# A change to a kernel

A Trainium2 kernel in raw Bass for eight cores. Each change is traced through the code before it is run; then its result is given, and at the end why.

## The inputs

From the reference program:

~~~python
kernel_name = 'mk_adj_preln_d4_adj_r2_6d0a5b'
~~~

The reference program's inputs, by name, type and shape, before any split over the cores:

~~~text
x: float32 [16, 512, 128]
adj: float32 [512, 512]
L0_gnn_W1: float32 [256, 128]
L0_gnn_b1: float32 [256]
L0_gnn_g1: float32 [256]
L0_gnn_be1: float32 [256]
L0_gnn_W2: float32 [128, 256]
L0_gnn_b2: float32 [128]
L0_gnn_g2: float32 [128]
L0_gnn_be2: float32 [128]
L1_gnn_Wg0: float32 [128, 128]
L1_gnn_bg0: float32 [128]
L1_gnn_Wg1: float32 [128, 128]
L1_gnn_bg1: float32 [128]
L1_gnn_Wih: float32 [4, 512, 128]
L1_gnn_Whh: float32 [4, 512, 128]
L1_gnn_bih: float32 [4, 512]
L1_gnn_bhh: float32 [4, 512]
L2_gnn_w1_loop: float32 [128, 128]
L2_gnn_w1_neigh: float32 [128, 128]
L2_gnn_b1: float32 [128]
L2_gnn_w2_loop: float32 [128, 128]
L2_gnn_w2_neigh: float32 [128, 128]
L2_gnn_b2: float32 [128]
L3_gnn_Wc: float32 [128, 128]
L3_gnn_bc: float32 [128]
L3_gnn_g1: float32 [128]
L3_gnn_be1: float32 [128]
L3_gnn_Wq: float32 [128, 128]
L3_gnn_Wk: float32 [128, 128]
L3_gnn_Wv: float32 [128, 128]
L3_gnn_Wo: float32 [128, 128]
L3_gnn_bo: float32 [128]
L3_gnn_g2: float32 [128]
L3_gnn_be2: float32 [128]
L3_gnn_W1: float32 [128, 256]
L3_gnn_b1: float32 [256]
L3_gnn_W2: float32 [256, 128]
L3_gnn_b2: float32 [128]
L3_gnn_g3: float32 [128]
L3_gnn_be3: float32 [128]
~~~

## The kernel

This version passes the check below. Parts that the changes do not touch are left out, as marked.

~~~python
import concourse.bass as bass
from concourse import mybir
from contextlib import ExitStack
P = 128
F32 = mybir.dt.float32
F32R = mybir.dt.float32r
ALU = mybir.AluOpType
ACT = mybir.ActivationFunctionType
X_AXIS = mybir.AxisListType.X
CORES = 8
GRAPHS, NODES, D = 16, 512, 128
OWN = GRAPHS // CORES
NT = NODES // P
HID = 256
HEADS, HD = 4, 32
EPS = 1e-5
SCALE = 1.0 / (HD ** 0.5)
SQUARINGS = 11
# ... lines 19 to 27 left out
for _name, _n in (("ident", 1), ("L0_W1", 2), ("L0_W2", 2),
# ... lines 29 to 34 left out
PAIRS = GRAPHS // 2
LN_TILES = [2 * NT] * PAIRS + [NT] * (4 * OWN) + [1] * (NT * OWN) + [NT] * OWN
LN_AT = [sum(LN_TILES[:j]) for j in range(len(LN_TILES))]
LN_L1, LN_L2, LN_L3 = PAIRS, PAIRS + OWN, PAIRS + 2 * OWN
LN_X1, LN_X2, LN_OUT = PAIRS + 3 * OWN, PAIRS + 4 * OWN, PAIRS + (4 + NT) * OWN
SECOND = list(range(OWN, GRAPHS)) + list(range(OWN))
S_SLOT, RMAX_SLOT, PA_SLOT = 2, 6, 10
CELLS = [(p, s) for p in range(1, 5) for s in range(p)]
GATES = [(0, 2, 3) if s == 0 else (0, 2, 1, 3) for _, s in CELLS]
LOADS = [(0, (gate,)) for gate in GATES[0]]
for _n in range(1, len(CELLS)):
    LOADS += [(_n, (0, 2)), (_n, (3,) if CELLS[_n][1] == 0 else (1, 3))]
# ... lines 47 to 57 stand in the diff
STACK = len(PRODUCTS) * HD
UNSTACKED = 4
PT_TURNS = 4
KEPT_BY_DVE = [q for q in range(TURNS) if q % 2 == 1]
def build(nc, d, out):
    with ExitStack() as ctx:
        v, a, g, t = nc.vector, nc.scalar, nc.gpsimd, nc.tensor
        def sb(name, shape, dt=F32, where=ctx):
            return where.enter_context(nc.sbuf_tensor(name, shape, dt))
        def sem(name):
            return ctx.enter_context(nc.semaphore(name))
        PS = ctx.enter_context(nc.psum_tensor("PS", [P, 8, NODES], F32))
        def bank(i):
            return PS[:, i, :]
        def bank_tiles(i):
            return PS[:, i, :].rearrange("p (t d) -> p t d", t=NT)
        W = sb("W", [P, NBLOCKS, P])
# ... lines 75 to 77 left out
        ones = sb("ones", [P, P])
        MHALF = sb("MHALF", [P, 2 * NT])
        X = sb("X", [P, OWN, NT, D])
        adjT = sb("adjT", [P, NT, NODES])
# ... lines 82 to 110 left out
        hn = sb("hn", [P, 2, NT, D])
# ... lines 112 to 114 left out
        rowsum, colsum, deg, dinv, rabs, any_, applied, eig_vec, trace_parts = (tiny[:, NT * i:NT * i + NT] for i in range(9))
        rmax, shift, rshift, trace, inv_trace, norm_scale, lam = (tiny[:, 9 * NT + i:9 * NT + i + 1] for i in range(7))
        den, num = (tiny[:, 9 * NT + 7 + i:9 * NT + 8 + i] for i in range(2))
        row_sums = tiny[:, 9 * NT + 9:9 * NT + 9 + NT]
# ... lines 119 to 134 left out
        with ExitStack() as late:
# ... lines 136 to 142 left out
            GA = sb("GA", [P, OWN, 4, NODES], where=late)
# ... lines 144 to 149 left out
        vec_row = GA[:, 1, 3, :]
# ... lines 151 to 153 left out
        SUM = sb("SUM", [P, TILES, HEADS])
# ... lines 155 to 180 left out
        ident = W[:, 0, :]
# ... lines 182 to 189 left out
        def row4(name):
            return row(name).unsqueeze(1).to_broadcast([P, NT, D])
        def tiles(ap):
# ... lines 193 to 199 left out
        ln_stats, ln_moments, ln_var, ln_rstd, ln_scale, ln_bias = (sem(f"ln_{n}") for n in ("stats", "moments", "var", "rstd", "scale", "bias"))
# ... lines 201 to 205 left out
        e_done, e_act, e_dve, e_trace, e_sum, e_total, e_scale, e_start, e_vec, e_row, e_den = (
            sem(f"eig_{n}") for n in ("done", "act", "dve", "trace", "sum", "total", "scale", "start", "vec", "row", "den"))
        stacked = [[sem(f"stacked{k}_{pair}") for pair in range(HEADS // 2)] for k in range(OWN)]
        nd_ok, nd_ps, two_ok, lamI_ok = (sem(n) for n in ("nd_ok", "nd_ps", "two_ok", "lamI_ok"))
# ... lines 210 to 221 left out
        f_hT, f_hF, f_half, f_c1, f_h1, f_z, f_zh, f_zl, f_c2, f_o = (
            sem(f"f_{n}") for n in ("hT", "hF", "half", "c1", "h1", "z", "zh", "zl", "c2", "o"))
# ... lines 224 to 236 left out
        def dve_moments(dve, j, src):
# ... lines 238 to 247 left out
            v.tensor_scalar(NMEAN[:, at], MV[:, at, 0], -1.0, None, ALU.mult).then_inc(ln_var, 1)
# ... lines 249 to 251 left out
        def pool_scales(pool, j):
            pool.wait_ge(ln_rstd, j + 1)
            if j < PAIRS:
                both = ln_of(RSTD, j).rearrange("p (b t) -> p b t", b=2)
                g.tensor_tensor(both, both, dinv.unsqueeze(1).to_broadcast([P, 2, NT]), ALU.mult).then_inc(ln_scale, 1)
                pool.wait_ge(ln_scale, j + 1)
            g.tensor_tensor(ln_of(NBIAS, j), ln_of(NMEAN, j), ln_of(RSTD, j), ALU.mult).then_inc(ln_bias, 1)
# ... lines 259 to 261 left out
        def act_norm_relu(act, j, first, b, dst):
            act.wait_ge(ln_bias, j + 1)
            for i in range(NT):
                last = a.activation(dst[:, i, :], x_rows(b)[:, i, :], ACT.Relu, bias=ln_of(NBIAS, j, first + i), scale=ln_of(RSTD, j, first + i))
                if j >= PAIRS and i % 2 == 1:
                    last.then_inc(own_norm, 1)
            return last
# ... lines 269 to 282 left out
        def transposes(ps, blocks):
            for i, x in enumerate(blocks):
                last = t.transpose(ps[:, i, :], x, ident)
            return last
        EIG = (6, 7)
        def eig_src(s):
            return PA if s % 2 == 0 else PB
        def eig_dst(s):
            return PB if s % 2 == 0 else PA
# ... lines 292 to 295 left out
        def act_kept(n):
            return sum(x in BLOCKS_BY_ACT for x in range(n))
        def wait_kept(eng, n):
            if act_kept(n):
                eng.wait_ge(e_act, act_kept(n))
            if n - act_kept(n):
                eng.wait_ge(e_dve, n - act_kept(n))
        def pe_half(pe, n, half):
            s, r = n // NT, n % NT
            if half == 0:
# ... lines 306 to 309 left out
                elif r >= 2:
                    if n - 2 in BLOCKS_BY_ACT:
                        pe.wait_ge(e_act, act_kept(n - 1))
                    else:
                        pe.wait_ge(e_dve, n - 1 - act_kept(n - 1))
                elif s in NORMED:
                    pe.wait_ge(e_total, NORMED.index(s) + 1)
            for m in (2 * half, 2 * half + 1):
                last = t.matmul(bank(EIG[n % 2]), eig_src(s)[:, m, r * P:(r + 1) * P], eig_src(s)[:, m, :], start=m == 0, stop=m == NT - 1)
            if half == 1:
                last.then_inc(e_done, 1)
        def pe_block(pe, n):
            pe_half(pe, n, 0)
            pe_half(pe, n, 1)
        def pe_blocks(pe, blocks):
            for n in range(*blocks):
                pe_block(pe, n)
        def pe_norm(pe, s):
            pe.wait_ge(e_trace, NORMED.index(s) + 1)
            wait_kept(pe, NT * s)
            t.matmul(bank(EIG[1])[:, 0:NT], ones[:], trace_parts, start=True, stop=True).then_inc(e_sum, 1)
        def act_block(act, n):
            s, r = n // NT, n % NT
            if s in NORMED:
# ... lines 334 to 340 stand in the diff
            for n in range(*blocks):
                if n in BLOCKS_BY_ACT:
                    act_block(act, n)
        def dve_trace(dve, s):
            wait_kept(dve, NT * s)
            for m in range(NT):
                last = v.scalar_tensor_tensor(trace_rows[:, m, :], eig_src(s)[:, m, m * P:(m + 1) * P].bitcast(F32), 1.0, ident,
                                              ALU.mult, ALU.mult, accum_out=trace_parts[:, m:m + 1])
            last.then_inc(e_trace, 1)
        def dve_scale(dve, s):
            i = NORMED.index(s)
            dve.wait_ge(e_sum, i + 1)
            v.reduce_sum(trace, bank(EIG[1])[:, 0:NT], X_AXIS).then_inc(e_total, 1)
# ... lines 354 to 356 left out
            v.scalar_tensor_tensor(norm_scale, inv_trace, 512.0, inv_trace, ALU.mult, ALU.mult).then_inc(e_scale, 1)
        def dve_block(dve, n):
            s, r = n // NT, n % NT
            if s in NORMED:
                dve.wait_ge(e_scale, 2 * NORMED.index(s) + 2)
            dve.wait_ge(e_done, n + 1)
            if s in NORMED:
                v.tensor_scalar(eig_dst(s)[:, r, :], bank(EIG[n % 2]), norm_scale, None, ALU.mult).then_inc(e_dve, 1)
            else:
                v.tensor_copy(eig_dst(s)[:, r, :], bank(EIG[n % 2])).then_inc(e_dve, 1)
        def dve_blocks(dve, blocks):
            for n in range(*blocks):
                if n not in BLOCKS_BY_ACT:
                    dve_block(dve, n)
# ... lines 371 to 376 left out
        with nc.Block() as block:
            @block.sync
            def _(sp):
                def x_load(j):
                    sp.dma_start(X[:] if j == 0 else XR[:, 2 * j - OWN:2 * j - OWN + 2], d["x"][:, 2 * j:2 * j + 2]).then_inc(x_in[j], 16)
                sp.dma_start(adjT[:], d["adjT"]).then_inc(adjT_in, 16)
# ... lines 383 to 393 left out
                sp.wait_ge(nd_ok, 1)
# ... lines 395 to 408 left out
            def _(act):
                def load_table(func):
                    a.activation(unused[:, tables[0]:tables[0] + 1], ones[:, 0:1], func)
                    tables[0] += 1
                tables = [0]
                def setup():
                    act.wait_ge(adjT_in, 16)
                    for m in range(NT):
                        a.activation(matH[:, m, :], adjT[:, m, :], ACT.Copy).then_inc(mat_hi, 1)
                def normalize(b):
# ... lines 419 to 421 left out
                    act_norm_relu(act, b // 2, NT * (b % 2), b, hn[:, b % 2]).then_inc(norm_ok, 1)
                def row_bounds(m):
                    act.wait_ge(s_ok, m + 1)
                    a.activation(PA[:, m, :], PB[:, m, :].bitcast(F32), ACT.Abs, accum_out=rabs[:, m:m + 1]).then_inc(rabs_ok, 1)
                def scaled(m):
                    act.wait_ge(rshift_ok, 1)
                    a.activation(PA[:, m, :], PB[:, m, :].bitcast(F32), ACT.Copy, scale=rshift).then_inc(pa_scaled, 1)
                def first_pass():
                    for b in range(4):
                        normalize(b)
                        if b == 1:
                            act.wait_ge(setup_sums, 3)
                            a.activation(rs_row[:], PS[0:RANK1, 6, :], ACT.Copy).then_inc(rs_ok, 1)
# ... lines 435 to 446 left out
                def second_pass():
                    act_blocks(act, E_BN1)
                    act.wait_ge(bn_affine, 1)
                    for i, b in enumerate(SECOND):
                        if i >= 2:
                            act.wait_ge(y_ok, i - 1)
                        for h in range(2):
                            last = a.activation(hr[:, i % 2, h, :], H1[:, h, b, :], ACT.Relu, bias=AFF[:, 2 + h:3 + h], scale=AFF[:, h:h + 1])
                        last.then_inc(hr_ok, 1)
                    act_block(act, E_BN2[0])
                    act.wait_ge(bn_affine, 2)
                    for k in range(OWN):
# ... lines 459 to 475 stand in the diff
                        a.activation(aggS[:, k, :], bank(3 * k), ACT.Copy).then_inc(g_kept1, 1)
                    for k in range(OWN):
                        act.wait_ge(g_w1, k + 1)
                        a.activation(HF[:, k, :], bank(3 * k + 1), ACT.Relu).then_inc(hf_ok, 1)
                def gates(k, n, js):
                    p, s = CELLS[n]
                    width = NODES // p
                    for j in js:
                        gate = GATES[n][j]
                        act.wait_ge(l_gate[k], sum(len(x) for x in GATES[:n]) + j + 1)
                        a.activation(GA[:, k, gate, 0:width], gate_bank(k, n, gate), ACT.Tanh if gate == 2 else ACT.Sigmoid,
# ... lines 487 to 501 left out
                def layer2():
                    for k in range(OWN):
                        act_block(act, E_LN2[0] + 2 * k)
                        act_norm_relu(act, LN_L2 + k, 0, k, hn[:, k])
                    for k in range(OWN):
                        act.wait_ge(f_hT, k + 1)
                        a.activation(hF[:, k, :], bank(3 * k), ACT.Copy).then_inc(f_hF, 1)
                    for k in range(OWN):
                        act.wait_ge(own_agg, OWN + k + 1)
                        a.activation(aggS[:, k, :], bank(3 * k + 1), ACT.Copy).then_inc(own_kept, 1)
                    act_block(act, E_LN2[0] + NT)
                    for k in range(OWN):
                        act.wait_ge(f_c1, k + 1)
                        a.activation(h1F[:, k, :], bank(3 * k + 2), ACT.Relu, bias=col("L2_b1")).then_inc(f_h1, 1)
                    act_block(act, E_LN2[0] + NT + 2)
# ... lines 517 to 535 stand in the diff
                        a.activation(hF[:, k, :], bank(4 * k), ACT.Copy, scale=two_over[:]).then_inc(p_xpF, 1)
                    x1_kept(0)
                    projections_kept(0)
                    load_table(ACT.Exp)
                    x1_kept(1)
                    exps(0)
                    projections_kept(1)
                    exps(1)
                def x1_kept(k):
                    act.wait_ge(p_t, k + 1)
                    a.activation(h1F[:, k, :], bank(4 * k + 2), ACT.Copy).then_inc(p_x1F, 1)
                def projections_kept(k):
                    for part in range(2):
                        act.wait_ge(p_proj, 2 * k + part + 1)
                        a.activation(qk[:, k, part, 0, :], bank(4 * k + (3, 0)[part]), ACT.Copy).then_inc(p_hi, 1)
                    act.wait_ge(p_v, k + 1)
                    a.activation(vT[:, k], bank_tiles(4 * k + 1), ACT.Copy).then_inc(p_vc, 1)
                def exps(q):
                    for h in range(2):
                        n = 2 * q + h
                        act.wait_ge(at_m, n + 1)
                        a.activation(SM[:, q % 3, h, :], SM[:, q % 3, h, :], ACT.Exp, bias=MN[:, q % 3, h:h + 1], scale=-1.0,
                                     accum_out=SUM[:, q // 2, n % HEADS:n % HEADS + 1]).then_inc(at_e, 1)
                def sums_kept(tile):
# ... lines 560 to 562 left out
                    a.activation(RF[:, tile % 2, :], bank(6 + tile % 2)[:, P:2 * P], ACT.Copy).then_inc(at_rf, 1)
                def attention():
                    for q in range(TURNS):
# ... lines 566 to 569 left out
                        for h in range(1 if q in KEPT_BY_DVE else 2):
                            act.wait_ge(at_t, 2 * q + h + 1)
                            a.activation(PT[:, q % PT_TURNS, h, :], bank(4 + h), ACT.Copy).then_inc(at_pa, 1)
                        if q + 2 < TURNS:
                            exps(q + 2)
                def feedforward():
                    for k in range(OWN):
                        act.wait_ge(m_t, k + 1)
                        a.activation(hF[:, k, :], bank(ff_bank(k, 0)), ACT.Copy).then_inc(m_xF, 1)
# ... lines 579 to 589 left out
                heads()
# ... lines 591 to 593 left out
            def _(pool):
                def low_part(b):
# ... lines 596 to 599 left out
                    g.tensor_tensor(hnL[:, b % 2], hn[:, b % 2], hnH[:, b % 2].bitcast(F32), ALU.subtract).then_inc(lo_ok, 1)
# ... lines 601 to 606 left out
                g.memset(ones[:], 1.0).then_inc(const_ok, 1)
                g.memset(MHALF[:], -0.5).then_inc(const_ok, 1)
                pool.wait_ge(const_ok, 2)
                for m in range(2, NT):
                    pool.wait_ge(mat_hi, m + 1)
                    g.tensor_tensor(matL[:, m, :], adjT[:, m, :], matH[:, m, :].bitcast(F32), ALU.subtract).then_inc(mat_lo_pool, 1)
# ... lines 613 to 622 left out
                for b in range(GRAPHS):
# ... lines 624 to 628 left out
                    if 0 <= m < NT:
                        pool.wait_ge(adj_in, 16)
                        g.tensor_tensor(PB[:, m, :], adjN[:, m, :], adjT[:, m, :], ALU.add).then_inc(s_ok, 1)
# ... lines 632 to 635 left out
                for j in range(LN_L1, LN_L2):
# ... lines 637 to 651 left out
                for i in range(TILES - 1):
# ... lines 653 to 655 left out
                    g.tensor_scalar(Z1[:, k, j, :], Z[:, k, j, :], ln_of(RSTD, LN_X2 + i), ln_of(NBIAS, LN_X2 + i), ALU.mult, ALU.add).then_inc(q_aff, 1)
                    pool.wait_ge(q_aff, i + 1)
                    g.tensor_tensor(Z1[:, k, j, :], Z1[:, k, j, :], row("L3_g2"), ALU.mult).then_inc(q_mul, 1)
# ... lines 659 to 668 left out
            def _(dve):
                count = [0]
                def step(ins):
                    count[0] += 1
                    ins.then_inc(dve_step, 1)
                    dve.wait_ge(dve_step, count[0])
# ... lines 675 to 677 left out
                def diagonal(src, lo):
                    for m in range(NT):
                        last = v.tensor_copy(matH[:, m, m * P:(m + 1) * P], src(m))
                    step(last)
# ... lines 682 to 685 left out
                def high_part(b):
# ... lines 687 to 689 left out
                    v.tensor_copy(hnH[:, b % 2], hn[:, b % 2]).then_inc(hi_ok, 1)
                def setup():
                    dve.wait_ge(adjT_in, 16)
                    step(v.reduce_sum(colsum, adjT[:], X_AXIS))
                    dve.wait_ge(vec_in, 16)
                    step(v.scalar_tensor_tensor(deg, colsum, 1.0, cols("adj_diag"), ALU.add, ALU.subtract))
                    x_moments(0)
                    dve.wait_ge(w_ident, 16)
                    for m in range(NT):
                        last = v.tensor_tensor(Dg[:, m, :], adjT[:, m, m * P:(m + 1) * P], ident, ALU.add)
                    last.then_inc(dg_ok, 1)
                    for m in range(2):
                        dve.wait_ge(mat_hi, m + 1)
                        last = v.tensor_tensor(matL[:, m, :], adjT[:, m, :], matH[:, m, :].bitcast(F32), ALU.subtract)
# ... lines 704 to 717 left out
                def bn_moments(js):
                    for j in js:
                        last = v.bn_aggr(bmv[:, j, :], bst[:, j, :, :])
                    step(last)
                    v.tensor_scalar(bve[:, js[0]:js[-1] + 1], bmv[:, js[0]:js[-1] + 1, 1], EPS, None, ALU.add).then_inc(bn_var, 1)
                def aggregated(b):
# ... lines 724 to 726 left out
                    v.tensor_tensor(aggS[:, b % 2, :], bank(b % 2), dinvB[:], ALU.mult).then_inc(agg_kept, 1)
                def eig_start(b):
# ... lines 729 to 734 left out
                    if b == RMAX_SLOT + 4:
                        dve.wait_ge(shift_ps, 1)
                        step(v.tensor_scalar(shift, bank(6)[:, P:P + 1], 1e-30, None, ALU.max))
                        v.reciprocal(rshift, shift).then_inc(rshift_ok, 1)
                    if b == PA_SLOT + NT:
                        dve.wait_ge(pa_scaled, NT)
                        for m in range(NT):
                            blk = slice(m * P, (m + 1) * P)
                            last = v.tensor_tensor(PA[:, m, blk], PA[:, m, blk].bitcast(F32), ident, ALU.add)
                        last.then_inc(pa_ok, 1)
                def first_pass():
# ... lines 746 to 763 left out
                    step(v.tensor_tensor(AFF[:, 0:2], bve[:, 0:2], cols("L0_g1"), ALU.mult))
                    step(v.tensor_tensor(AFF[:, 2:4], bmv[:, 0:2, 0], AFF[:, 0:2], ALU.mult))
                    v.tensor_tensor(AFF[:, 2:4], cols("L0_be1"), AFF[:, 2:4], ALU.subtract).then_inc(bn_affine, 1)
                    dve_blocks(dve, E_BN1)
                def mask(part):
                    if part == 0:
                        step(v.tensor_scalar(NB[:], adjN[:], 0.0, None, ALU.is_gt))
                    if part == 1:
                        step(v.reduce_max(any_, NB[:], X_AXIS))
                    if part == 2:
                        step(v.tensor_scalar(NB[:], NB[:], 1.0, 1e9, ALU.subtract, ALU.mult))
                    if part == 3:
                        for m in range(NT):
                            v.tensor_scalar(NB[:, m, :], NB[:, m, :], any_[:, m:m + 1], None, ALU.mult)
                        v.tensor_scalar(NS[:], any_, -SCALE, None, ALU.mult).then_inc(mask_ok, 1)
                def rank1_factors(part):
                    if part == 0:
                        dve.wait_ge(rs_ok, 1)
                        v.tensor_scalar(sign[:], ident[0:RANK1, 0:RANK1], -2.0, 1.0, ALU.mult, ALU.add)
                        v.tensor_copy(one_rows[:], ones[0:2, :])
                        v.tensor_copy(bias_high[:], ROW[0:RANK1, 0:len(RANK1_ROWS), :])
                        step(v.tensor_copy(rs_high[:], rs_row[:]))
                    if part == 1:
                        v.tensor_scalar(bias_signed[:], bias_high[:].bitcast(F32), sign[:, 1:2], None, ALU.mult)
                        step(v.tensor_scalar(rs_signed[:], rs_high[:].bitcast(F32), sign[:, 2:3], None, ALU.mult))
                    if part == 2:
                        v.scalar_tensor_tensor(flat(bias_rows[:]), flat(ROW[0:RANK1, 0:len(RANK1_ROWS), :]), ident[0:RANK1, 1:2], flat(bias_signed[:]),
                                               ALU.mult, ALU.add)
                        v.scalar_tensor_tensor(sum_rows[:], rs_row[:], ident[0:RANK1, 2:3], rs_signed[:], ALU.mult, ALU.add).then_inc(rank1_ok, 1)
                def second_pass():
                    dve.wait_ge(agg_ok, GRAPHS)
                    diagonal(lambda m: adjT[:, m, m * P:(m + 1) * P], adj_lo)
# ... lines 796 to 804 left out
                    step(v.tensor_tensor(bmean[:, 2:3], bmv[:, 2:3, 0], col("L0_b2"), ALU.add))
                    step(v.tensor_tensor(bmean[:, 2:3], col("L0_b2"), bmean[:, 2:3], ALU.subtract))
                    dve.wait_ge(bn_rstd, 2)
                    step(v.tensor_tensor(AFF[:, 4:5], bve[:, 2:3], col("L0_g2"), ALU.mult))
                    step(v.tensor_tensor(AFF[:, 5:6], bmean[:, 2:3], AFF[:, 4:5], ALU.mult))
                    v.tensor_tensor(AFF[:, 5:6], AFF[:, 5:6], col("L0_be2"), ALU.add).then_inc(bn_affine, 1)
                    dve_block(dve, E_BN2[0] + 1)
                    dve_block(dve, E_BN2[0] + 3)
                    for k in range(OWN):
# ... lines 814 to 820 stand in the diff
                def rows_split(layer, k):
                    for half in range(2):
                        rows = slice(2 * half, 2 * half + 2)
                        dve.wait_ge(own_norm, 2 * (OWN * layer + k) + half + 1)
                        v.tensor_copy(hnH[:, k, rows], hn[:, k, rows]).then_inc(own_hi, 1)
                        dve.wait_ge(own_hi, 2 * (OWN * layer + k) + half + 1)
# ... lines 827 to 838 stand in the diff
                    p, s = CELLS[n]
                    width = NODES // p
                    gate, cc = GA[:, k, :, 0:width], CC[:, k, 0:width]
                    done = sum(len(x) for x in GATES[:n])
                    dve.wait_ge(l_act[k], done + 2)
                    if s == 0:
                        v.tensor_tensor(cc, gate[:, 0], gate[:, 2], ALU.mult).then_inc(l_c[k], 1)
                    else:
                        v.tensor_tensor(IG[:, k, 0:width], gate[:, 0], gate[:, 2], ALU.mult)
                        dve.wait_ge(l_act[k], done + 3)
                        step(v.tensor_tensor(FC[:, k, 0:width], gate[:, 1], cc, ALU.mult))
                        v.tensor_tensor(cc, IG[:, k, 0:width], FC[:, k, 0:width], ALU.add).then_inc(l_c[k], 1)
                def hidden(k, n):
# ... lines 852 to 856 left out
                    v.tensor_tensor(dst, GA[:, k, 3, 0:width], TC[:, k, 0:width], ALU.mult).then_inc(l_h[k], 1)
                def lstm_blocks(slot):
                    for i in range(*halves_before(slot)):
                        if i % 2 == 1:
                            dve_blocks(dve, (E_LSTM[0] + i // 2, E_LSTM[0] + i // 2 + 1))
                def lstm():
# ... lines 863 to 869 left out
                        cell_state(1, n)
                    dve_trace(dve, NORMED[1])
                    hidden(1, len(CELLS) - 1)
                    for k in range(OWN):
                        dve.wait_ge(rows_T, OWN + k + 1)
                        v.tensor_tensor(X[:, k], X[:, k], bank_tiles(RING * k), ALU.add).then_inc(x_ok, 1)
                        own_moments(LN_L2, k)
# ... lines 877 to 892 stand in the diff
                    rows_split(1, 1)
                    for k in range(OWN):
                        v.scalar_tensor_tensor(X[:, k], hn[:, k], 0.5, X[:, k], ALU.mult, ALU.add).then_inc(f_half, 1)
                    dve_block(dve, E_LN2[0] + NT + 1)
# ... lines 897 to 925 stand in the diff
                    v.tensor_scalar(two_over[:], two_over[:], 2.0, None, ALU.mult).then_inc(two_ok, 1)
                def head_moments(k):
                    dve.wait_ge(p_wc, k + 1)
                    dve_moments(dve, LN_X1 + k, lambda i: bank_tiles(4 * k + 1)[:, i, :])
                def head_gain(k):
                    dve.wait_ge(ln_moments, LN_X1 + k + 1)
                    for i in range(NT):
                        last = v.scalar_tensor_tensor(x1[:, k, i, :], bank_tiles(4 * k + 1)[:, i, :], MV[:, LN_AT[LN_X1 + k] + i, 0:1],
                                                      row("L3_g1"), ALU.subtract, ALU.mult)
                    last.then_inc(p_mul, 1)
                def head_rows(k):
                    dve.wait_ge(p_mul, k + 1)
                    dve.wait_ge(ln_rstd, LN_X1 + k + 1)
                    for i in range(NT):
                        last = v.scalar_tensor_tensor(x1[:, k, i, :], x1[:, k, i, :], ln_of(RSTD, LN_X1 + k, i), row("L3_be1"), ALU.mult, ALU.add)
                    step(last)
                    v.scalar_tensor_tensor(x1[:, k], x1[:, k], 0.0, hn[:, k], ALU.max, ALU.add).then_inc(p_x1, 1)
# ... lines 943 to 946 left out
                def heads():
                    head_moments(0)
                    head_gain(0)
                    head_rows(0)
                    head_moments(1)
                    head_gain(1)
                    low_parts(0)
                    head_rows(1)
                    dve.wait_ge(mask_ok, 1)
                    for q in range(2):
                        mask_scores(q)
                    low_parts(1)
                def mask_scores(q):
# ... lines 960 to 962 left out
                    for h in range(2):
                        dve.wait_ge(at_s, 2 * q + h + 1)
                        v.tensor_tensor_reduce(out=SM[:, q % 3, h, :], in0=bank(2 * (q % 2) + h), in1=NB[:, j, :], scale=NS[:, j:j + 1],
                                               scalar=3e38, op0=ALU.add, op1=ALU.min, accum_out=MN[:, q % 3, h:h + 1]).then_inc(at_m, 1)
                def sums(tile):
                    dve.wait_ge(at_e, HEADS * (tile + 1))
                    step(v.reciprocal(RS[:, tile], SUM[:, tile]))
                    if tile >= 2:
                        dve.wait_ge(at_rt, tile - 1)
                    v.tensor_copy(RB[:, tile % 2], RS[:, tile, :].unsqueeze(2).to_broadcast([P, HEADS, HD])).then_inc(at_rb, 1)
                def output(tile):
# ... lines 974 to 976 left out
                    v.tensor_tensor(oT[:, tile % 2, :], bank(6 + tile % 2)[:, 0:P], RF[:, tile % 2, :], ALU.mult).then_inc(at_o, 1)
# ... lines 978 to 984 left out
                def attention():
# ... lines 986 to 1004 left out
                    step(v.scalar_tensor_tensor(tile, Z[:, OWN - 1, NT - 1, :], MV[:, LN_AT[LN_X2 + TILES - 1], 0:1], row("L3_g2"),
                                                ALU.subtract, ALU.mult))
                    dve.wait_ge(ln_rstd, LN_X2 + TILES)
                    v.scalar_tensor_tensor(x1[:, OWN - 1, NT - 1, :], tile, ln_of(RSTD, LN_X2 + TILES - 1), row("L3_be2"),
                                           ALU.mult, ALU.add).then_inc(q_last, 1)
                def feedforward():
                    for k in range(OWN):
                        dve.wait_ge(m_w2, k + 1)
                        dve.wait_ge(x2b_ok, NT * (k + 1))
                        step(v.tensor_tensor(Z[:, k], bank_tiles(ff_bank(k, 3)), x2b[:, k], ALU.add))
                        dve_moments(dve, LN_OUT + k, lambda i: Z[:, k, i, :])
                        for i in range(NT):
                            last = v.scalar_tensor_tensor(Z1[:, k, i, :], Z[:, k, i, :], MV[:, LN_AT[LN_OUT + k] + i, 0:1], row("L3_g3"), ALU.subtract, ALU.mult)
                        step(last)
                        dve.wait_ge(xb_ok, k + 1)
                        dve.wait_ge(ln_rstd, LN_OUT + k + 1)
                        for i in range(NT):
                            last = v.scalar_tensor_tensor(Z[:, k, i, :], Z1[:, k, i, :], ln_of(RSTD, LN_OUT + k, i), X[:, k, i, :], ALU.mult, ALU.add)
# ... lines 1023 to 1032 left out
                heads()
# ... lines 1034 to 1036 left out
            def _(pe):
                def setup():
                    pe.wait_ge(const_ok, 2)
                    pe.wait_ge(adjT_in, 16)
                    for i in range(NT):
                        for m in range(NT):
                            last = t.matmul(bank(6)[:, i:i + 1], adjT[:, m, i * P:(i + 1) * P], ones[:, 0:1], start=m == 0, stop=m == NT - 1)
# ... lines 1044 to 1046 left out
                    for m in range(NT):
                        last = t.matmul(bank(7)[:, m * P:(m + 1) * P], dinv[:, m:m + 1].to_broadcast([P, P]), ident, start=True, stop=True)
                    last.then_inc(setup_sums, 1)
                    pe.wait_ge(rowsum_ok, 1)
                    for m in range(NT):
                        last = t.matmul(PS[0:RANK1, 6, m * P:(m + 1) * P], rowsum[:, m:m + 1].to_broadcast([P, RANK1]), ident, start=True, stop=True)
# ... lines 1053 to 1058 left out
                def eig_start(b):
                    if b == RMAX_SLOT + 1:
                        pe.wait_ge(rs_ok, 1)
                        pe.wait_ge(rmax_ok, 1)
                        t.transpose(PS[0:1, 6, 0:P], rmax, ident).then_inc(rmaxT_ok, 1)
                    if b == RMAX_SLOT + 3:
                        pe.wait_ge(c11_ok, 1)
                        t.matmul(bank(6)[:, P:P + 1], ones[0:1, :], c11[:, 0:1], start=True, stop=True).then_inc(shift_ps, 1)
                def first_pass():
# ... lines 1068 to 1071 left out
                    for b in range(GRAPHS):
                        pe.wait_ge(agg_kept, b + 1)
                        if b >= 2:
                            pe.wait_ge(h_kept, b - 1)
                        for h in range(2):
                            last = t.matmul(bank(2 + 2 * (b % 2) + h), w("L0_W1", h), aggS[:, b % 2, :], start=True, stop=True)
                        last.then_inc(h_ok, 1)
                        if b + 2 < GRAPHS:
# ... lines 1080 to 1087 stand in the diff
                            pe.wait_ge(bn2_stats, i - 3)
                        to = bank(i % 4 if i < GRAPHS - OWN else 4 + i - (GRAPHS - OWN))
                        for h in range(2):
                            last = t.matmul(to, w("L0_W2", h), hr[:, i % 2, h, :], start=h == 0, stop=h == 1)
                        last.then_inc(y_ok, 1)
                    pe_blocks(pe, E_BN2)
                    for k in range(OWN):
                        pe.wait_ge(yaff_ok, k + 1)
                        transposes(bank_tiles(3 * k), [yaff[:, k, i * P:(i + 1) * P] for i in range(NT)]).then_inc(rows_T, 1)
                def layer1():
# ... lines 1098 to 1119 stand in the diff
                        t.matmul(bank(3 * k + 1), w("L1_Wg1"), aggS[:, k, :], start=False, stop=True).then_inc(g_w1, 1)
                    pe_norm(pe, NORMED[0])
                def x_part(k, n, between=None):
                    p, s = CELLS[n]
                    if p == 1:
                        pe.wait_ge(hf_ok, k + 1)
                        src = HF[:, k, :]
                    else:
# ... lines 1128 to 1150 left out
                def lstm_halves(slot):
                    for i in range(*halves_before(slot + 1)):
                        pe_half(pe, E_LSTM[0] + i // 2, i % 2)
                def lstm():
# ... lines 1155 to 1171 left out
                    for k in range(OWN):
                        pe.wait_ge(l_h[k], len(CELLS))
                        transposes(bank_tiles(RING * k), [LG[:, k, i * P:(i + 1) * P] for i in range(NT)]).then_inc(rows_T, 1)
                        if k == 0:
                            pe_norm(pe, NORMED[1])
                def layer2():
                    pe_blocks(pe, (E_LN2[0], E_LN2[0] + NT))
                    pe.wait_ge(x_ok, 2 * OWN)
                    for k in range(OWN):
                        pe.wait_ge(own_norm, 2 * (OWN + k + 1))
                        transposes(bank_tiles(3 * k), [hn[:, k, i, :] for i in range(NT)]).then_inc(f_hT, 1)
                        over_nodes_split(bank(3 * k + 1), hnH[:, k], hnL[:, k], pe=pe, parts=2 * (OWN + k)).then_inc(own_agg, 1)
                    n = E_LN2[0] + NT
                    pe_block(pe, n)
                    for k in range(OWN):
# ... lines 1187 to 1190 left out
                        pe_block(pe, n + 1 + k)
                    for k in range(OWN):
                        pe.wait_ge(f_h1, k + 1)
                        to_node_major(bank_tiles(3 * k), h1F[:, k, :], w("L2_w2_neigh")).then_inc(f_z, 1)
                        if k == 0:
                            pe_block(pe, n + 3)
                    for k in range(OWN):
                        t.matmul(bank(3 * k + 1), w("L2_w2_loop"), h1F[:, k, :], start=True, stop=False)
                        if k == 0:
                            pe_norm(pe, NORMED[2])
                        pe_block(pe, n + 4 + k)
                    for k in range(OWN):
                        pe.wait_ge(f_zl, k + 1)
                        over_nodes_split(bank(3 * k + 1), zH[:, k], zL[:, k], start=False).then_inc(f_c2, 1)
                        pe_block(pe, n + 6 + k)
# ... lines 1206 to 1221 stand in the diff
                            last = t.matmul(bank(4 * k)[:, m * P:(m + 1) * P], hn[:, k, m, :], lamI[:], start=False, stop=m == NT - 1)
                        last.then_inc(p_xp, 1)
                    for k in range(OWN):
                        t.matmul(bank_tiles(4 * k + 1), one_rows[:], bias_of("L3_bc", 2).unsqueeze(1).to_broadcast([2, NT, D]), start=True, stop=False)
                        pe.wait_ge(p_xpF, k + 1)
                        to_node_major(bank_tiles(4 * k + 1), hF[:, k, :], w("L3_Wc"), biased=True).then_inc(p_wc, 1)
                    for k in range(OWN):
                        if k == 0:
                            keep_warm(bank(6), 8)
                        pe.wait_ge(p_x1, k + 1)
                        transposes(bank_tiles(4 * k + 2), [x1[:, k, i, :] for i in range(NT)]).then_inc(p_t, 1)
                        if k == 0:
                            keep_warm(bank(3), 4)
                        else:
                            scores(1)
                        pe.wait_ge(p_x1F, k + 1)
                        for part, name in enumerate(("L3_Wq", "L3_Wk")):
                            t.matmul(bank(4 * k + (3, 0)[part]), w(name), h1F[:, k, :], start=True, stop=True).then_inc(p_proj, 1)
                        to_node_major(bank_tiles(4 * k + 1), h1F[:, k, :], w("L3_Wv")).then_inc(p_v, 1)
                        if k == 0:
                            keep_warm(bank(6), 4)
                            pe.wait_ge(p_lo, 2)
                            pe.wait_ge(p_vc, 1)
                            scores(0)
                def keep_warm(ps, products):
                    for _ in range(products):
                        t.matmul(ps[:, 0:P], ones[:], ident, start=True, stop=True)
# ... lines 1249 to 1282 left out
                def sums_T(tile):
                    pe.wait_ge(at_rb, tile + 1)
                    t.transpose(bank(6 + tile % 2)[:, P:2 * P], RB[:, tile % 2].rearrange("p h e -> p (h e)"), ident).then_inc(at_rt, 1)
# ... lines 1286 to 1337 left out
                heads()
                attention()
                feedforward()
def shared_inputs(inputs):
# ... lines 1342 to 1346 left out
    blocks = {"ident": np.eye(P, dtype=np.float32)}
    for name, n in ((n, BLOCKS[n][1]) for n in BLOCKS if n != "ident"):
# ... lines 1349 to 1358 left out
    return {
        "adjN": np.ascontiguousarray(adj.reshape(NT, P, NODES).transpose(1, 0, 2)),
        "adjT": np.ascontiguousarray(adj.T.reshape(NT, P, NODES).transpose(1, 0, 2)),
# ... lines 1362 to 1385 left out
~~~

## The check

Each version is built for the chip and then run in the instruction-level simulator with its race detector on. The run must end, and the outputs must be finite and agree with the reference within bounds. A version can fail by a data race, a semaphore race, a deadlock, NaN or inf, wrong values, a read of memory that it has not written, or a refusal by the build. The simulator fills memory that was never written with NaN and refuses most reads of bytes that still belong to an earlier tile.

## Change 1, to the kernel above

~~~diff
--- before.py
+++ after.py
@@ -47,11 +47,11 @@
 GATES_UP_TO = [sum(len(gates) for _, gates in LOADS[:i + 1]) for i in range(len(LOADS))]
 RING = 3
 PACKED = (3, 4)
-E_BN1, E_BN2, E_LN1, E_LSTM, E_LN2, E_LN3 = (0, 4), (4, 8), (8, 16), (16, 28), (28, 40), (40, 44)
-NORMED = (4, 7, 9)
+E_BN1, E_BN2, E_LN1, E_G1, E_LSTM, E_LN2 = (0, 6), (6, 10), (10, 16), (16, 20), (20, 32), (32, 44)
+NORMED = (5, 8, 10)
 LSTM_HALVES = [2, 2, 2, 0, 2, 2, 2, 1, 1, 2, 0, 2, 2, 0, 1, 1, 2, 0, 0, 0]
 assert sum(LSTM_HALVES) == 2 * (E_LSTM[1] - E_LSTM[0])
-BLOCKS_BY_ACT = [n for n in range(NT * SQUARINGS) if n >= E_LN3[0] or n % 2 == 0 and not E_LSTM[0] <= n < E_LSTM[1]]
+BLOCKS_BY_ACT = [0, 1, 2, 3, 6, 8, 10, 11, 12, 14, 16, 18] + [n for n in range(*E_LN2) if n % 2 == 0 or n >= NT * (SQUARINGS - 1)]
 TILES = OWN * NT
 TURNS = 2 * TILES
 PRODUCTS = ((1, 0), (0, 1), (0, 0))
@@ -334,7 +334,7 @@
                 act.wait_ge(e_scale, 2 * NORMED.index(s) + 2)
             act.wait_ge(e_done, n + 1)
             if s == SQUARINGS - 1:
-                a.activation(eig_dst(s)[:, r, :], bank(EIG[n % 2]), ACT.Copy, accum_out=row_sums[:, r:r + 1]).then_inc(e_act, 1)
+                a.activation(eig_dst(s)[:, r, :], bank(EIG[n % 2]), ACT.Copy, scale=norm_scale, accum_out=row_sums[:, r:r + 1]).then_inc(e_act, 1)
             else:
                 a.activation(eig_dst(s)[:, r, :], bank(EIG[n % 2]), ACT.Copy, scale=norm_scale if s in NORMED else 1.0).then_inc(e_act, 1)
         def act_blocks(act, blocks):
@@ -459,17 +459,18 @@
                         a.activation(yaff[:, k, :], bank(4 + k), ACT.Identity, bias=AFF[:, 5:6], scale=AFF[:, 4:5]).then_inc(yaff_ok, 1)
                     act_block(act, E_BN2[0] + 2)
                 def layer1():
-                    for k in range(OWN):
-                        act_block(act, E_LN1[0] + 2 * k)
-                        act_norm_relu(act, LN_L1 + k, 0, k, hn[:, k])
+                    act_blocks(act, (E_LN1[0], E_LN1[0] + 4))
+                    act_norm_relu(act, LN_L1, 0, 0, hn[:, 0])
+                    act_blocks(act, (E_LN1[0] + 4, E_LN1[1]))
+                    act_norm_relu(act, LN_L1 + 1, 0, 1, hn[:, 1])
                     for k in range(OWN):
                         act.wait_ge(own_agg, k + 1)
                         a.activation(aggS[:, k, :], bank(3 * k + 1), ACT.Copy).then_inc(own_kept, 1)
-                    act_block(act, E_LN1[0] + NT)
+                    act_block(act, E_G1[0])
                     for k in range(OWN):
                         act.wait_ge(g_w0, k + 1)
                         a.activation(h1H[:, k, :], bank(3 * k + 2), ACT.Relu).then_inc(g_h1h, 1)
-                    act_block(act, E_LN1[0] + NT + 2)
+                    act_block(act, E_G1[0] + 2)
                     load_table(ACT.Sigmoid)
                     for k in range(OWN):
                         act.wait_ge(g_agg1, k + 1)
@@ -517,19 +518,18 @@
                     for k in range(OWN):
                         act.wait_ge(f_z, k + 1)
                         a.activation(flat(zH[:, k]), bank(3 * k), ACT.Copy).then_inc(f_zh, 1)
-                    act_block(act, E_LN2[0] + 2 * NT)
+                    act_blocks(act, (E_LN2[0] + 2 * NT, E_LN2[0] + 2 * NT + 2))
                     for k in range(OWN):
                         act.wait_ge(f_c2, k + 1)
                         a.activation(oF[:, k, :], bank(3 * k + 1), ACT.Relu, bias=col("L2_b2")).then_inc(f_o, 1)
-                    act_block(act, E_LN2[0] + 2 * NT + 2)
+                        act_block(act, E_LN2[0] + 2 * NT + 2 + k)
                 def heads():
-                    act_blocks(act, E_LN3)
-                    act_norm_relu(act, LN_L3, 0, 0, hn[:, 0])
                     act.wait_ge(e_vec, 1)
                     a.activation(vec_row, bank(EIG[1]), ACT.Copy).then_inc(e_row, 1)
                     act.wait_ge(e_row, 1)
                     a.activation(GA[:, 1, 2, :], vec_row, ACT.Square, accum_out=den).then_inc(e_den, 1)
-                    act_norm_relu(act, LN_L3 + 1, 0, 1, hn[:, 1])
+                    for k in range(OWN):
+                        act_norm_relu(act, LN_L3 + k, 0, k, hn[:, k])
                     for k in range(OWN):
                         act.wait_ge(two_ok, 1)
                         act.wait_ge(p_xp, k + 1)
@@ -814,7 +814,7 @@
                         dve.wait_ge(rows_T, k + 1)
                         v.tensor_tensor(X[:, k], X[:, k], bank_tiles(3 * k), ALU.add).then_inc(x_ok, 1)
                         own_moments(LN_L1, k)
-                    dve_block(dve, E_LN1[0] + 1)
+                    dve_block(dve, E_LN1[0] + 3)
                 def own_moments(ln, k):
                     dve.wait_ge(x_ok, ln - LN_L1 + k + 1)
                     dve_moments(dve, ln + k, lambda i: X[:, k, i, :])
@@ -827,12 +827,12 @@
                         v.tensor_tensor(hnL[:, k, rows], hn[:, k, rows], hnH[:, k, rows].bitcast(F32), ALU.subtract).then_inc(own_lo, 1)
                 def layer1():
                     rows_split(0, 0)
-                    dve_block(dve, E_LN1[0] + 3)
+                    dve_block(dve, E_LN1[0] + 5)
                     rows_split(0, 1)
                     for k in range(OWN):
                         dve.wait_ge(g_h1h, k + 1)
                         v.scalar_tensor_tensor(h1L[:, k, :], bank(3 * k + 2), 0.0, h1H[:, k, :].bitcast(F32), ALU.max, ALU.subtract).then_inc(g_h1l, 1)
-                        dve_block(dve, E_LN1[0] + NT + 2 * k + 1)
+                        dve_block(dve, E_G1[0] + 2 * k + 1)
                     dve_trace(dve, NORMED[0])
                     dve_scale(dve, NORMED[0])
                 def cell_state(k, n):
@@ -877,16 +877,14 @@
                         if k == 0:
                             dve_scale(dve, NORMED[1])
                     dve_block(dve, E_LN2[0] + 1)
-                def vector_applied(tiles):
-                    if tiles[0] == 0:
+                def vector_applied(m):
+                    if m == 0:
                         dve.wait_ge(e_row, 1)
-                    for m in tiles:
-                        v.scalar_tensor_tensor(GA[:, 0, m, :], vec_row, 1.0, adjT[:, m, :], ALU.mult, ALU.mult, accum_out=applied[:, m:m + 1])
-                        last = v.scalar_tensor_tensor(GA[:, 1, 0, m * P:(m + 1) * P], vec_row[:, m * P:(m + 1) * P], 1.0, ident, ALU.mult, ALU.mult,
-                                                      accum_out=eig_vec[:, m:m + 1])
-                    if tiles[-1] == NT - 1:
+                    last = v.scalar_tensor_tensor(GA[:, 0, m, :], vec_row, 1.0, adjT[:, m, :], ALU.mult, ALU.mult, accum_out=applied[:, m:m + 1])
+                    if m == NT - 1:
                         step(last)
-                        v.scalar_tensor_tensor(GA[:, 1, 1, 0:NT], applied, 1.0, eig_vec, ALU.mult, ALU.mult, accum_out=num).then_inc(nd_ok, 1)
+                        dve.wait_ge(e_vec, 2)
+                        v.scalar_tensor_tensor(GA[:, 1, 1, 0:NT], applied, 1.0, bank(EIG[0])[:, 0:2 * NT:2], ALU.mult, ALU.mult, accum_out=num).then_inc(nd_ok, 1)
                 def layer2():
                     rows_split(1, 0)
                     dve_block(dve, E_LN2[0] + 3)
@@ -897,29 +895,30 @@
                     for k in range(OWN):
                         dve.wait_ge(f_zh, k + 1)
                         v.tensor_tensor(flat(zL[:, k]), bank(3 * k), flat(zH[:, k].bitcast(F32)), ALU.subtract).then_inc(f_zl, 1)
-                        dve_block(dve, E_LN2[0] + NT + 3 + 2 * k)
                         if k == 0:
+                            dve_block(dve, E_LN2[0] + NT + 3)
                             dve_trace(dve, NORMED[2])
                             dve_scale(dve, NORMED[2])
-                    dve_block(dve, E_LN2[0] + 2 * NT + 3)
                     for k in range(OWN):
                         dve.wait_ge(rows_T, 2 * OWN + k + 1)
                         dve.wait_ge(f_half, k + 1)
                         v.scalar_tensor_tensor(X[:, k], bank_tiles(3 * k + 2), 0.5, X[:, k], ALU.mult, ALU.add).then_inc(x_ok, 1)
                         if k == 0:
                             own_moments(LN_L3, 0)
+                            dve.wait_ge(e_act, act_kept(E_LN2[1]))
+                            v.tensor_copy(start_vec[:], row_sums).then_inc(e_start, 1)
                 def laplacian():
                     own_moments(LN_L3, 1)
-                    dve.wait_ge(e_act, act_kept(E_LN3[1]))
-                    v.tensor_copy(start_vec[:], row_sums).then_inc(e_start, 1)
                     rows_split(2, 0)
-                    vector_applied((0, 1))
+                    vector_applied(0)
+                    vector_applied(1)
                     rows_split(2, 1)
-                    vector_applied((2, 3))
+                    vector_applied(2)
+                    vector_applied(3)
                     dve.wait_ge(nd_ps, 1)
                     dve.wait_ge(e_den, 1)
                     step(v.reciprocal(lam, den))
-                    step(v.tensor_tensor(lam, lam, bank(EIG[0])[:, 0:1], ALU.mult))
+                    step(v.tensor_tensor(lam, lam, bank(EIG[0])[:, 2 * NT:2 * NT + 1], ALU.mult))
                     step(v.tensor_scalar(lam, lam, 1e-8, None, ALU.add))
                     v.tensor_scalar(lamI[:], ident, lam, -0.5, ALU.mult, ALU.mult).then_inc(lamI_ok, 1)
                     step(v.reciprocal(two_over[:], lam))
@@ -1080,8 +1079,8 @@
                             aggregate(b + 2)
                         eig_start(b)
                 def second_pass():
+                    pe_blocks(pe, E_BN1)
                     pe.wait_ge(h_kept, GRAPHS)
-                    pe_blocks(pe, E_BN1)
                     for i in range(GRAPHS):
                         pe.wait_ge(hr_ok, i + 1)
                         if 4 <= i < GRAPHS - OWN:
@@ -1098,22 +1097,22 @@
                     pe.wait_ge(adj_lo, 1)
                     pe.wait_ge(w_late, 16)
                     pe.wait_ge(yaff_ok, OWN)
-                    pe_blocks(pe, (E_LN1[0], E_LN1[0] + NT))
+                    pe_blocks(pe, E_LN1)
                     for k in range(OWN):
                         over_nodes_split(bank(3 * k + 1), hnH[:, k], hnL[:, k], pe=pe, parts=2 * k).then_inc(own_agg, 1)
-                    pe_block(pe, E_LN1[0] + NT)
+                    pe_block(pe, E_G1[0])
                     pe.wait_ge(rank1_ok, 1)
                     for k in range(OWN):
                         for i in range(NT):
                             t.matmul(bank_tiles(3 * k + 2)[:, i, :], sum_rows[:, i * P:(i + 1) * P], bias_of("L1_bg0"), start=i == 0, stop=False)
                         pe.wait_ge(own_kept, k + 1)
                         to_node_major(bank_tiles(3 * k + 2), aggS[:, k, :], w("L1_Wg0"), biased=True).then_inc(g_w0, 1)
-                        pe_block(pe, E_LN1[0] + NT + 1 + k)
+                        pe_block(pe, E_G1[0] + 1 + k)
                     for k in range(OWN):
                         pe.wait_ge(g_h1l, k + 1)
                         over_nodes_split(bank(3 * k), tiles(h1H[:, k, :]), tiles(h1L[:, k, :])).then_inc(g_agg1, 1)
                         if k == 0:
-                            pe_block(pe, E_LN1[0] + NT + 3)
+                            pe_block(pe, E_G1[0] + 3)
                     for k in range(OWN):
                         t.matmul(bank(3 * k + 1), bias_of("L1_bg1"), sum_rows[:], start=True, stop=False)
                         pe.wait_ge(g_kept1, k + 1)
@@ -1206,16 +1205,23 @@
                     for k in range(OWN):
                         pe.wait_ge(f_o, k + 1)
                         transposes(bank_tiles(3 * k + 2), [oF[:, k, i * P:(i + 1) * P] for i in range(NT)]).then_inc(rows_T, 1)
-                    pe_blocks(pe, E_LN3)
-                def heads():
+                    eig_vector()
+                    keep_warm(bank(5), 8)
+                def eig_vector():
+                    power = eig_src(SQUARINGS)
                     pe.wait_ge(e_start, 1)
                     for m in range(NT):
-                        last = t.matmul(bank(EIG[1]), start_vec[:, m:m + 1].to_broadcast([P, P]), eig_src(SQUARINGS)[:, m, :], start=m == 0, stop=m == NT - 1)
+                        last = t.matmul(bank(EIG[1]), start_vec[:, m:m + 1].to_broadcast([P, P]), power[:, m, :], start=m == 0, stop=m == NT - 1)
                     last.then_inc(e_vec, 1)
+                    for r in range(NT):
+                        for m in range(NT):
+                            last = t.matmul(bank(EIG[0])[:, 2 * r:2 * r + 2], power[:, m, r * P:(r + 1) * P], start_vec[:, m:m + 1].to_broadcast([P, 2]), start=m == 0, stop=m == NT - 1)
+                    last.then_inc(e_vec, 1)
+                def heads():
                     for k in range(OWN):
                         over_nodes_split(bank(4 * k), hnH[:, k], hnL[:, k], stop=False, pe=pe, parts=2 * (2 * OWN + k))
                     pe.wait_ge(nd_ok, 1)
-                    t.matmul(bank(EIG[0])[:, 0:1], ones[:], num, start=True, stop=True).then_inc(nd_ps, 1)
+                    t.matmul(bank(EIG[0])[:, 2 * NT:2 * NT + 1], ones[:], num, start=True, stop=True).then_inc(nd_ps, 1)
                     pe.wait_ge(lamI_ok, 1)
                     for k in range(OWN):
                         for m in range(NT):
~~~

### Trace

1. Hunks in order.
 - Constants: E_BN1 (0,6), E_BN2 (6,10), E_LN1 (10,16), new E_G1 (16,20), E_LSTM (20,32), E_LN2 (32,44); E_LN3 gone; NORMED (5,8,10); new BLOCKS_BY_ACT.
 - `act_kept_block` for s = 10: `scale=norm_scale` added beside `accum_out`.
 - ACT layer1: blocks 10..13, a norm, blocks 14..15, a norm, then E_G1.
 - ACT layer2: blocks 40, 41, then 42 and 43 after each `oF`. ACT heads: `vec_row` first, then both norms.
 - DVE: blocks 13, 15, 17, 19; `vector_applied(m)` reads bank 6 columns 0:8:2 in place of `eig_vec`; layer2 drops two blocks and moves `start_vec`/`e_start` into k = 0; laplacian reads column 8.
 - PE: E_BN1 blocks before the `h_kept` wait; layer1 renumbered; `eig_vector()` and `keep_warm(bank(5), 8)` at the end of layer2; num goes to bank 6 column 8.

2. Is every block kept exactly once? ACT's list is 0,1,2,3,6,8,10,11,12,14,16,18 plus 32,34,36,38,40,41,42,43: 20 blocks. ACT issues 0..3, 6, 8, 10,11,12, 14, 16, 18, then 32, 34, 36, 38, 40, 41, 42, 43. DVE issues 4,5 (`dve_blocks(dve, E_BN1)`), 7, 9, 13, 15, 17, 19, the LSTM's 20..31, 33, 35, 37, 39. Together that is 44 = 4 * 11, in rising order on each engine. PE issues 0..5, 6..9, 10..15, 16, 17, 18, 19, 20..31, 32..35, 36, 37, 38, 39, 40, 41, 42, 43. The counts match.

3. Can the early E_BN1 blocks deadlock or trample banks? They write banks 6 and 7; the `h_kept` wait still stands before the y products write banks 0..5. Block 4 has r = 0 and needs blocks 0..3, all ACT's. Block 5 has r = 1. Block 6 needs block 4: `e_dve >= 5 - act_kept(5)` = 5 - 4 = 1. DVE keeps 4 and 5 after its first `bn_affine`, and ACT waits for `bn_affine` only after blocks 0..3. No cycle shows. The full wait at the start of block 0 is in left-out lines.

4. Layer1 cycle? PE 10 needs 8 (ACT, before layer1), 11 needs 9 (DVE), 12 needs all to 11, 14 needs 12, 15 needs 13. DVE does 13 before `rows_split(0, 0)`, which needs ACT's first norm; ACT reaches that after 12. DVE's 15 needs PE 15, which needs only 13. Then `rows_split(0, 1)` needs ACT's second norm, after 14. Each wait points backwards. E_G1 repeats the same shape: 18 needs 16, 19 needs 17, which follows the first `g_h1l`.

5. Do the normalisations sit on block edges? s = 5 starts at block 20, and `pe_norm(pe, NORMED[0])` is issued after 19 and `wait_kept(20)`. s = 8 starts at 32, after the LSTM. s = 10 starts at 40 = n + 4 with n = 36, and `pe_norm(pe, NORMED[2])` stands before it. DVE's trace follows block 39. ACT's 40 waits for `e_scale` 6. The new scale is a [P,1] operand, the form the other branch already uses. Range: if eigenvalues start near 2, five squarings give 2^32 and the next product 2^64; later scalings keep 512 or less after each norm. fp32 holds these values.

6. Layer2 tail order. ACT: 40, 41, wait `f_c2` 1, `oF` 0, 42, wait `f_c2` 2, `oF` 1, 43. PE: 40, 41, f_c2 for k = 0, 42 (needs 40), f_c2 for k = 1, 43 (needs 41). Consistent. PE then issues `transposes(bank_tiles(3 * k + 2), ...)`: k = 0 into bank 2, k = 1 into bank 5, each with `rows_T` +1.

7. `eig_vector`: the source is eig_src(11) = PB, which is eig_dst(10). PE waits `e_start` 1, which DVE posts after `e_act >= 20`, so banks 6 and 7 and PB are free or complete. The small products write columns 2r:2r+2 of bank 6, one group after another. By the Trainium skill's PSUM page, `first_mm` clears written bits and not data, so finished columns survive, including when num later starts at column 8. `e_vec` reaches 2 only after these, and DVE waits for 2 before reading columns 0, 2, 4, 6. The dtype declaration of `start_vec` is in left-out lines; its earlier pairing with the same PB matrix in a matmul is printed.

8. Does `keep_warm(bank(5), 8)` write a bank someone still needs? It runs `t.matmul(ps[:, 0:P], ones[:], ident, start=True, stop=True)` eight times, with no wait. Bank 5 holds the k = 1 transpose from step 6. Its reader is DVE's `v.scalar_tensor_tensor(X[:, k], bank_tiles(3 * k + 2), 0.5, X[:, k], ...)` at k = 1.

9. DVE's order there, by hand. k = 0: wait `rows_T` 5, read bank 2, `x_ok` +1, `own_moments(LN_L3, 0)`, wait `e_act` 20, copy `start_vec`, `e_start` +1. k = 1: wait `rows_T` 6, wait `f_half` 2, read bank 5, `x_ok` +1.
 PE's order: transposes into 2 and 5, wait `e_start` 1, 4 + 16 matmuls, then 8 writes to bank 5.
 The last thing PE has from DVE is `e_start`, posted before the k = 1 read of bank 5. Between that wait and `keep_warm` no `pe.wait_ge` stands. PE does not wait for `x_ok` at 6 there. Nothing places DVE's read before PE's write.

10. Could some other chain order it? The waits inside `eig_vector` are one, on `e_start`. ACT's instructions are not waited on by PE in this stretch. The opposite order, read after `keep_warm`, would give DVE the ident product in place of transposed rows in columns 0..127. The PSUM page also says that two engines on one bank and quadrant at once raise a collision, and that it is software's task to put a semaphore between them. The pair is unordered on every schedule, whatever the simulated timing.

11. Remaining places. ACT's `vec_row` copy waits `e_vec` 1 for bank 7. `nd_ok` gates the num matmul, and `lamI_ok` follows the read of column 8. No earlier fault was found, and waits before layer2's end all close. The forecast is that the run reaches the end of layer2 and the race detector reports PE's matmul into bank 5 against DVE's read of the same bank.

Verdict before the run: it fails with a data race (chance of passing: 4 in 100).

### Result

The version failed with a data race.

~~~text
PsumBankConflict: PSUM bank conflict (core 0): PE WRITE(PS) and the earlier DVE READ(PS) both use PSUM bank 5, partitions 0-31, and nothing orders them: the earlier instruction is DVE instruction #477 and engine PE is only synchronized with DVE instructions through #476.
Prior Instruction I-1908 : DVE TensorScalarPtr wait:S[f_half]>=2 out=[dt.float32@X_set+512:[[1024, 128], [1, 512]]] in=[dt.float32@PS_set+2560:[[4096, 128], [1, 512]], 0.5, dt.float32@X_set+512:[[1024, 128], [1, 512]]] op0=AluOpType.mult reverse0=False op1=AluOpType.add reverse1=False apply_transpose=False is_tensor_scalar_addr=False is_scalar_tensor_tensor=True is_tensor_tensor_scan=False negate_second_output=False  update:S[own_x]++1
Current Instruction I-3348 :  PE Matmult out=[dt.float32@PS_set+2560:[[4096, 128], [1, 128]]] in=[dt.float32@W_set:[[6656, 128], [1, 128]], dt.float32@ones_set:[[128, 128], [1, 128]]] start_tensor_calc=True stop_tensor_calc=True tile_size=(128, 128) tile_position=(0, 0) 
~~~

## Trying a fix

Steps 8 to 10 found it: `keep_warm(bank(5), 8)` is PE's I-3348, and DVE #477 (I-1908) is the k = 1 read. `e_start` synchronizes PE only through #476. Bank 3's readers are already behind PE's wait for `f_zl` at 2, so it needs no new wait.

~~~diff
--- before.py
+++ after.py
@@ -1207,5 +1207,5 @@
                         transposes(bank_tiles(3 * k + 2), [oF[:, k, i * P:(i + 1) * P] for i in range(NT)]).then_inc(rows_T, 1)
                     eig_vector()
-                    keep_warm(bank(5), 8)
+                    keep_warm(bank(3), 8)
                 def eig_vector():
                     power = eig_src(SQUARINGS)
~~~

Both printed readers of bank 3, ACT's `zH` copy and DVE's `zL` subtraction, end before `f_zl` reaches 2, and the next printed use of bank 3 is PE's own in `heads`. No count changes. Bank 5 is next written after `lamI_ok`, behind DVE's read. The risk is a second fault in the reordered head, such as the strided read of bank 6 or memory shared in left-out lines. Chance of passing: 86 in 100.

The patched version passed the check.

The run confirms the repair in the simulator; the patched version was not run on a chip. Moving the filler products cures the race: PE's wait for `f_zl` already stands behind bank 3's last readers. It adds no wait and gives up no part of the change. "Both printed readers of bank 3" holds only since `to_node_major` last wrote it: ACT's `hF` copy reads `bank(3 * k)` earlier. No further printed place needs mending.

## Why change 1 failed

The Trainium skill's PSUM page gives the rule: accesses by two engines to one bank and quadrant need a semaphore between them. Before the change no filler product stood at the end of `layer2`, and DVE posted `e_start` in `laplacian`, after both trips.

A chip could be harmed, depending on timing: a collision mostly spoils the read, and products that land first replace columns 0 to 127 of the transposed rows.

The trace in hindsight. The forecast was right, by the true cause. Steps 8 to 10 decided it, and they hold.

Step 1 has two false items. "`act_kept_block` for s = 10": the function is `act_block`. "blocks 10..13, a norm, blocks 14..15": 13 and 15 are not in `BLOCKS_BY_ACT`, so ACT runs 10, 11, 12 and then 14, as step 2 lists.

The recounts hold: 20 + 24 = 44 blocks, `e_act` 20, `e_scale` 6, 4 + 16 matmuls.

Steps 3 and 4 rest partly on left-out waits in `pe_half` for the first half of a block; step 5's "eigenvalues start near 2" is a guess. The patched version's pass settles those doubts for the check, since only the bank of the filler products differs.

To carry over. When a change adds filler matmuls to a PSUM bank, find the last earlier access to that bank, in the quadrants written, by each other engine. Check that a chain of waits leads to PE from an increment on that access, or on a later compute instruction or drain of that engine, not from an earlier trip of the same loop.
